# A change to a kernel

A Trainium2 kernel in raw Bass. Each change is traced through the code before it is run; then its result is given, and at the end why.

## The inputs

From the reference program:

~~~python
kernel_name = 'mk_adj_resnorm_d1_adj_512_bc9177'
_drawn_inputs = setup_inputs
def setup_inputs(seed: int = 0):
    np.random.seed(seed)
    _w = jnp.asarray
    def _rec_inputs():
        import jax
        import jax.numpy as jnp
        _gk = jax.random.key(seed)
        x = 7.22e-05 + 1 * jax.random.normal(jax.random.fold_in(_gk, 1), (16, 1024, 512), jnp.float32)
        _w = (1.0 + jnp.arange(1024, dtype=jnp.float32)) ** -0.5
        _w = _w / _w.mean()
        _pij = jnp.clip(0.00390625 * _w[:, None] * _w[None, :], 0.0, 1.0)
        _a = jax.random.uniform(jax.random.fold_in(_gk, 2), (16, 1024, 1024)) < _pij
        adj = _a.astype(jnp.int32)
        return x, adj
    x, adj = _rec_inputs()
    def _L0_gnn_setup():
        import jax, jax.numpy as jnp
        import numpy as np
        EMBED_DIM = 512
        N_HEADS = 8
        HEAD_DIM = EMBED_DIM // N_HEADS
        NEG_INF = -1000000000.0
        key = jax.random.key(seed)
        ks = jax.random.split(key, 10)
        bs, n_agents = (64, 256)
        inputs = jax.random.normal(ks[0], (bs, n_agents, EMBED_DIM), dtype=jnp.float32)
        adj = jax.random.randint(ks[1], (bs, n_agents, n_agents), 0, 2, dtype=jnp.int32)
        s = 1.0 / np.sqrt(EMBED_DIM)
        Wq = jax.random.normal(ks[2], (EMBED_DIM, EMBED_DIM), dtype=jnp.float32) * s
        Wk = jax.random.normal(ks[3], (EMBED_DIM, EMBED_DIM), dtype=jnp.float32) * s
        Wv = jax.random.normal(ks[4], (EMBED_DIM, EMBED_DIM), dtype=jnp.float32) * s
        Wo = jax.random.normal(ks[5], (EMBED_DIM, EMBED_DIM), dtype=jnp.float32) * s
        bq = jnp.zeros((EMBED_DIM,), jnp.float32)
        bk = jnp.zeros((EMBED_DIM,), jnp.float32)
        bv = jnp.zeros((EMBED_DIM,), jnp.float32)
        bo = jnp.zeros((EMBED_DIM,), jnp.float32)
        return {'inputs': inputs, 'adj': adj, 'Wq': Wq, 'bq': bq, 'Wk': Wk, 'bk': bk, 'Wv': Wv, 'bv': bv, 'Wo': Wo, 'bo': bo}
    _L0_gnn_all = _L0_gnn_setup()
    _L0_gnn_in = {k: v for k, v in _L0_gnn_all.items() if k in ('Wq', 'bq', 'Wk', 'bk', 'Wv', 'bv', 'Wo', 'bo', )}
    del _L0_gnn_all
    return {
        "x": x,
        "adj": adj,
        "L0_gnn_Wq": _L0_gnn_in["Wq"],
        "L0_gnn_bq": _L0_gnn_in["bq"],
        "L0_gnn_Wk": _L0_gnn_in["Wk"],
        "L0_gnn_bk": _L0_gnn_in["bk"],
        "L0_gnn_Wv": _L0_gnn_in["Wv"],
        "L0_gnn_bv": _L0_gnn_in["bv"],
        "L0_gnn_Wo": _L0_gnn_in["Wo"],
        "L0_gnn_bo": _L0_gnn_in["bo"],
    }
def setup_inputs(seed=0):
    import zlib
    import numpy as np
    out = dict(_drawn_inputs(seed))
    spreads = {'L0_gnn_bq': (0.0, 0.348),
     'L0_gnn_bk': (0.0, 0.8),
     'L0_gnn_bv': (0.0, 0.1),
     'L0_gnn_bo': (0.0, 0.1)}
    factors = {}
    for name, (base, spread) in spreads.items():
        noise = np.random.default_rng([zlib.crc32(name.encode()), seed]).standard_normal(out[name].shape)
        drawn = base * np.exp(spread * noise) if base else spread * noise
        out[name] = jnp.asarray(drawn.astype(out[name].dtype))
    for name, factor in factors.items():
        out[name] = (out[name] * factor).astype(out[name].dtype)
    return out
~~~

## The kernel

This version passes the check below. Parts that the changes do not touch are left out, as marked.

~~~python
import concourse.bass as bass
from concourse import mybir
from contextlib import ExitStack
F32 = mybir.dt.float32
F32R = mybir.dt.float32r
BF16 = mybir.dt.bfloat16
I32 = mybir.dt.int32
U8 = mybir.dt.uint8
ALU = mybir.AluOpType
ACT = mybir.ActivationFunctionType
P = 128
BATCH, N, D = 16, 1024, 512
HEADS = 8
HD = D // HEADS
PAIRS = HEADS // 2
KD = D // P
QT = N // P
HALF = 512
BLK = 32
KB = P // BLK
FJ = N // BLK
SCALE = HD ** -0.5
SHRINK = -2.0 ** -80
LN_EPS = 1e-5
TERMS = ((0, 0), (0, 1), (1, 0))
def until(engine, sem, r, per, count):
    if not isinstance(r, int):
        engine.wait_ge(sem, r * per + count)
    elif r * per + count > 0:
        engine.wait_ge(sem, r * per + count)
def one(b):
    return slice(b, b + 1) if isinstance(b, int) else bass.ds(b, 1)
def project(nc, xt, wq, bq, wk, bk, wv, bv, qk_all, v_all):
    ROUND = 2
    ROUNDS = BATCH // ROUND
    QK_ITEMS, V_ITEMS = 2 * PAIRS, QT // 2
    PER_HALF = QK_ITEMS + V_ITEMS
    ITEMS = 2 * PER_HALF
    BANKS = 8
    QK_RING, V_RING = 4, 2
    with ExitStack() as ctx:
        def sb(name, shape, dt):
            return ctx.enter_context(nc.sbuf_tensor(name, shape, dt))
        def sem(name):
            return ctx.enter_context(nc.semaphore(name))
# ... lines 46 to 55 left out
        bank = [ctx.enter_context(nc.psum_tensor(f"bank{n}", [P, HALF], F32)) for n in range(BANKS)]
        w_in = sem("w_in")
        bias_in = sem("bias_in")
# ... lines 59 to 65 left out
        emptied = sem("emptied")
        qk_out = [sem(f"qk_out{n}") for n in range(QK_RING)]
        v_out = [sem(f"v_out{n}") for n in range(V_RING)]
        block = ctx.enter_context(nc.Block())
        def kind(n):
            half, m = n // PER_HALF, n % PER_HALF
            if m < QK_ITEMS:
                return half, (m // PAIRS, m % PAIRS), None
            return half, None, half * V_ITEMS + m - QK_ITEMS
        def qk_count(n):
            return n // PER_HALF * QK_ITEMS + min(n % PER_HALF, QK_ITEMS)
        def v_count(n):
            return n - qk_count(n)
# ... lines 79 to 85 left out
        def _(sp):
            def load_x(r, par):
                b = r * ROUND + par
                for half in range(2):
                    cols = slice(half * HALF, (half + 1) * HALF)
                    until(sp, x_split, r, 2 * ROUND, 2 * par + half - 1)
                    sp.nop(nofuse=True)
                    sp.dma_start(x_raw[:, :, cols],
                                 xt[one(b), :, cols].rearrange("o (k p) n -> p (o k) n", p=P)
                                 ).then_inc(x_in[half], 16)
# ... lines 96 to 99 left out
            def store(r, par, n):
                b = r * ROUND + par
                half, qk, tile = kind(n)
                until(sp, emptied, r, ROUND * ITEMS, par * ITEMS + n + 1)
                sp.nop(nofuse=True)
                if qk:
                    which, pair = qk
                    ring = qk_count(n) % QK_RING
                    sp.dma_start(qk_all[one(b), pair, :, which, half * HALF:(half + 1) * HALF]
                                 .rearrange("o p n -> p (o n)"),
                                 out_qk[:, ring, :]).then_inc(qk_out[ring], 16)
                else:
                    for a in range(KB):
                        sp.dma_start(v_all[one(b), :, :, KB * tile + a, :].rearrange("o h c d -> c (o h) d"),
                                     out_v[a * BLK:(a + 1) * BLK, tile % V_RING, :].rearrange("c (h d) -> c h d", h=HEADS)
                                     ).then_inc(v_out[tile % V_RING], 16)
            def batch(r, par):
                if isinstance(r, int) and par == 0:
                    load_x(r, 0)
                    with nc.allow_non_contiguous_dma(reason="512 bias values, once"):
                        for n, v in enumerate((bq, bk)):
                            sp.dma_start(bias_qk[:, n, :], v.rearrange("(g p) -> p g", p=P)).then_inc(bias_in, 16)
                    sp.dma_start(bias_v[:, :], bv.rearrange("(a n) -> a n", a=1).to_broadcast([P, D])
                                 ).then_inc(bias_in, 16)
                    for n, w in enumerate((wq, wk, wv)):
                        load_w(n, w)
                for n in range(ITEMS):
                    if n == 1 and par == 0:
                        load_x(r, 1)
                    if n == 1 and par == 1:
                        load_x(r + 1, 0)
                    store(r, par, n)
            for par in range(ROUND):
                batch(0, par)
            with sp.Fori(1, ROUNDS - 1) as r:
# ... lines 135 to 137 left out
            for n in range(ITEMS):
                if n == 1:
                    load_x(r, 1)
                store(r, 0, n)
            for n in range(ITEMS):
                store(r, 1, n)
            for n in range(QK_RING):
                sp.wait_ge(qk_out[n], 16 + BATCH * 2 * QK_ITEMS // QK_RING * 16)
            for n in range(V_RING):
                sp.wait_ge(v_out[n], KB * 16 + BATCH * QT // V_RING * KB * 16)
        @block.tensor
        def _(pe):
            def product(out, parts):
                terms = [(a, b, k) for a, b in TERMS for k in range(KD)]
                for n, (a, b, k) in enumerate(terms):
                    lhs, rhs = parts(a, b, k)
                    last = nc.tensor.matmul(out, lhs, rhs, start=n == 0, stop=n == len(terms) - 1)
                last.then_inc(filled, 1)
            x, w = (xt_hi, xt_lo), (w_hi, w_lo)
            def batch(r, par):
                for n in range(ITEMS):
                    half, qk, tile = kind(n)
                    if n % PER_HALF == 0:
                        until(pe, x_split, r, 2 * ROUND, 2 * par + half + 1)
                    if r is 0 and par == 0 and half == 0 and n in (0, PAIRS, QK_ITEMS):
                        pe.wait_ge(w_lo_done, 1 + n // PAIRS)
                    until(pe, emptied, r, ROUND * ITEMS, par * ITEMS + n - BANKS + 1)
                    out = bank[n % BANKS][:, :]
                    if qk:
                        which, pair = qk
                        product(out, lambda i, j, k: (w[i][:, which, k, pair * P:(pair + 1) * P],
                                                      x[j][:, par, k, half * HALF:(half + 1) * HALF]))
                    else:
                        product(out, lambda i, j, k: (x[i][:, par, k, tile * P:(tile + 1) * P], w[j][:, 2, k, :]))
            all_batches(pe, batch)
        @block.scalar
        def _(act):
            def split_x(r, par, half):
                until(act, x_in[half], r, 16 * ROUND, 16 * (par + 1))
                until(act, filled, r, ROUND * ITEMS, (par - 2) * ITEMS + (half + 1) * PER_HALF)
                cols = slice(half * HALF, (half + 1) * HALF)
                nc.scalar.activation(xt_hi[:, par, :, cols], x_raw[:, :, cols], ACT.Copy).then_inc(x_hi_done, 1)
            def batch(r, par, last=False):
                if r is 0 and par == 0:
                    split_x(0, 0, 0)
                    for n in range(3):
                        act.wait_ge(w_in, 16 * (n + 1))
                        nc.scalar.activation(w_hi[:, n, :, :], w_raw[:, :, :], ACT.Copy,
                                             scale=1.0 if n else SHRINK).then_inc(w_hi_done, 1)
                        if n == 0:
                            split_x(0, 0, 1)
                    act.wait_ge(bias_in, 48)
                    nc.scalar.activation(bias_qk[:, 0, :], bias_qk[:, 0, :], ACT.Copy, scale=SHRINK
                                         ).then_inc(bias_done, 1)
                    act.wait_ge(bias_done, 1)
                for n in range(ITEMS):
                    if n % PER_HALF == 3 and not last:
                        split_x(r if par == 0 else r + 1, 1 - par, n // PER_HALF)
            for par in range(ROUND):
                batch(0, par)
            with act.Fori(1, ROUNDS - 1) as r:
                for par in range(ROUND):
                    batch(r, par)
            batch(ROUNDS - 1, 0)
            batch(ROUNDS - 1, 1, last=True)
        @block.vector
        def _(dve):
            for n in range(QK_RING):
                dve.nop().then_inc(qk_out[n], 16)
            for n in range(V_RING):
                dve.nop().then_inc(v_out[n], KB * 16)
            def split_x(r, par, half):
                until(dve, x_hi_done, r, 2 * ROUND, 2 * par + half + 1)
                cols = slice(half * HALF, (half + 1) * HALF)
                nc.vector.tensor_tensor(xt_lo[:, par, :, cols], x_raw[:, :, cols],
                                        xt_hi[:, par, :, cols].bitcast(F32), ALU.subtract).then_inc(x_split, 1)
            def empty(r, par, n):
                half, qk, tile = kind(n)
                if qk:
                    which, pair = qk
                    m = qk_count(n)
                    until(dve, qk_out[m % QK_RING], r, 16 * ROUND * 2 * QK_ITEMS // QK_RING,
                          16 + 16 * ((par * 2 * QK_ITEMS + m) // QK_RING))
                    until(dve, filled, r, ROUND * ITEMS, par * ITEMS + n + 1)
                    nc.vector.tensor_scalar(out_qk[:, m % QK_RING, :], bank[n % BANKS][:, :],
                                            bias_qk[:, which, pair:pair + 1], None, ALU.add).then_inc(emptied, 1)
                else:
                    until(dve, v_out[tile % V_RING], r, KB * 16 * ROUND * QT // V_RING,
                          KB * 16 + KB * 16 * ((par * QT + tile) // V_RING))
                    until(dve, filled, r, ROUND * ITEMS, par * ITEMS + n + 1)
                    nc.vector.tensor_tensor(out_v[:, tile % V_RING, :], bank[n % BANKS][:, :], bias_v[:, :],
                                            ALU.add).then_inc(emptied, 1)
            def batch(r, par, last=False):
                if r is 0 and par == 0:
                    split_x(0, 0, 0)
                    for n in range(3):
                        dve.wait_ge(w_hi_done, n + 1)
                        nc.vector.scalar_tensor_tensor(out=w_lo[:, n, :, :], in0=w_raw[:, :, :],
                                                       scalar=1.0 if n else SHRINK, in1=w_hi[:, n, :, :].bitcast(F32),
                                                       op0=ALU.mult, op1=ALU.subtract).then_inc(w_lo_done, 1)
                        if n == 0:
                            split_x(0, 0, 1)
                    dve.wait_ge(bias_done, 1)
                for n in range(ITEMS):
                    empty(r, par, n)
                    if n % PER_HALF == 3 and not last:
                        split_x(r if par == 0 else r + 1, 1 - par, n // PER_HALF)
            for par in range(ROUND):
                batch(0, par)
            with dve.Fori(1, ROUNDS - 1) as r:
                for par in range(ROUND):
                    batch(r, par)
            batch(ROUNDS - 1, 0)
            batch(ROUNDS - 1, 1, last=True)
def attend(nc, x, adj, wo, bo, qk_all, v_all, inv_all, out):
    FIRST, LAST = 0, BATCH - 1
    T = QT // 2
    UNITS = HEADS
    STEPS = UNITS * T
    TILES = 2 * STEPS
    PAIRED = FJ // 2
    CUTS = (0, 6, 12, 16)
    CHUNKS = len(CUTS) - 1
    PIECES = 4
    AHEAD = 2
    RING = 2
    Z_RING = 3
    TAIL = 11
    ENDS = 4
    def out_slot(o):
        return o // QT * STEPS + 39 + T * (o % QT)
    def outs_of(b, t, shift=0):
        return [o for o in range(-2 * QT, QT if b != LAST else 0)
                if out_slot(o) + shift == t and b * QT + o >= 0]
    def masks_of(b, t, shift=0):
        if b is LAST:
            return []
        return [n for n in range(QT) if min(T * n + 2, STEPS - 3) + shift == t]
    def rounds(slot):
        for t in range(-AHEAD, 0):
            slot(FIRST, 0, t)
        for b in range(BATCH):
            for t in range(STEPS + (TAIL if b == LAST else 0)):
                slot(b, b % 2, t)
    def there(b, n, per):
        return not (b is FIRST and n < 0) and not (b is LAST and n >= per)
    with ExitStack() as ctx:
        def sb(name, shape, dt):
            return ctx.enter_context(nc.sbuf_tensor(name, shape, dt))
        def sem(name):
            return ctx.enter_context(nc.semaphore(name))
        wo_hi = sb("wo_hi", [P, PAIRS, D], F32R)
        wo_lo = sb("wo_lo", [P, PAIRS, D], F32R)
        bias_pad = sb("bias_pad", [P, D], F32R)
        ones = sb("ones", [P, P], F32R)
        qk_part = sb("qk_part", [P, 2, 2, T * P + N], F32R)
        q_part, k_part = qk_part[:, :, :, 0:T * P], qk_part[:, :, :, T * P:T * P + N]
        v_block = sb("v_block", [P, FJ, HD], F32)
        adj_in = sb("adj_in", [P, N], I32)
        mask = sb("mask", [P, 2, QT, N], U8)
        prob_first = sb("prob_first", [P, RING, N], F32)
        prob_second = sb("prob_second", [P, RING, N], F32)
        neg_max = sb("neg_max", [P, RING, 2], F32)
# ... lines 301 to 305 left out
        prob_t = sb("prob_t", [P, 2, FJ, 2, T, BLK], F32)
# ... lines 307 to 325 left out
        end_z = prob_second[:, :, :].rearrange("p a n -> p (a n)").rearrange("p (o n) -> p o n", o=ENDS)
        wo_raw = att[:, 0, 0:2, :].rearrange("p a (g n) -> p (a g) n", g=2)
        bias_raw = att[:, 0, 2, 0:D]
        adj_first = prob_t[:, 1, :, :, :, :].rearrange("p j e t r -> p (j e t r)").bitcast(I32)
        score = [ctx.enter_context(nc.psum_tensor(f"score{n}", [P, N], F32)) for n in range(2)]
        mixed = ctx.enter_context(nc.psum_tensor("mixed", [P, KB, HALF], F32))
        outp = mixed[:, 0, :]
        wo_in = sem("wo_in")
        bias_in = sem("bias_o_in")
        consts = sem("consts")
        wo_hi_done = sem("wo_hi_done")
        wo_lo_done = sem("wo_lo_done")
        qk_in = [sem(f"qk_in{n}") for n in range(2)]
        qk_hi_done = sem("qk_hi_done")
        qk_lo_done = sem("qk_lo_done")
        v_in = [sem(f"v_in{n}") for n in range(CHUNKS)]
        first_in = sem("first_in")
        first_made = sem("first_made")
        adj_done = sem("adj_done")
        x_in = [sem(f"x_in{n}") for n in range(2)]
        edges_made = sem("edges_made")
# ... lines 347 to 357 left out
        halves_kept = sem("halves_kept")
# ... lines 359 to 385 left out
        block = ctx.enter_context(nc.Block())
        def rows_of(t, b, q):
            return t[one(b), q * P:(q + 1) * P, :].rearrange("o p n -> p (o n)")
        def prob(t, e):
            return (prob_second if e else prob_first)[:, t % RING, :]
# ... lines 391 to 399 left out
        def _(sp):
            def load_q(b, u):
                h = u % HEADS
                of = slice(h % 2 * HD, (h % 2 + 1) * HD)
                until(sp, scored, b, STEPS, (u - 1) * T)
                for e in range(2):
                    sp.dma_start(q_part[e * HD:(e + 1) * HD, u % 2, 1, :].bitcast(F32),
                                 qk_all[one(b + u // UNITS), h // 2, of, 0, e * T * P:(e + 1) * T * P]
                                 .rearrange("o p n -> p (o n)")).then_inc(qk_in[u % 2], 16)
            def load_k(b, u, e):
                h = u % HEADS
                rows, of = slice(e * HD, (e + 1) * HD), slice(h % 2 * HD, (h % 2 + 1) * HD)
                until(sp, scored, b, STEPS, (u - 1) * T + e)
                sp.dma_start(k_part[rows, u % 2, 1, :].bitcast(F32),
                             qk_all[one(b + u // UNITS), h // 2, of, 1, :].rearrange("o p n -> p (o n)")
                             ).then_inc(qk_in[u % 2], 16)
# ... lines 416 to 421 left out
            def inv_row(b, u):
                return inv_all[u % HEADS:u % HEADS + 1, :, :, :]
            def store_inv(b, u):
                until(sp, inv_turned, b, UNITS, u + 1)
                until(sp, att_kept, b, PAIRS, u // 2 - PAIRS + 1)
                for i in range(KB):
                    sp.dma_start(inv_row(b, u)[:, :, i, :].rearrange("o c r -> (o c) r"),
                                 inv_t[i * BLK:i * BLK + QT, :]).then_inc(inv_out, 16)
            def load_inv(b, u):
                until(sp, inv_out, b, UNITS * KB * 16, (u + 1) * KB * 16)
                until(sp, att_kept, b, PAIRS, u // 2)
                sp.dma_start(inv_b[u % 2 * HD:(u % 2 + 1) * HD, :],
                             inv_row(b, u).rearrange("o c i r -> o (c i r)").to_broadcast([HD, N])).then_inc(inv_in, 16)
            def load_adj(b, n):
                until(sp, edges_made, b, QT, n)
                sp.dma_start(adj_in[:, :], rows_of(adj, b + 1, n)).then_inc(adj_done, 16)
            def load_x(b, o):
                until(sp, ready, b, QT, o - 1)
                sp.dma_start(x_res[:, o % 2, :], rows_of(x, b + o // QT, o % QT)).then_inc(x_in[o % 2], 16)
            def store(b, o):
                until(sp, finished, b, QT, o + 1)
                m = (b * QT + o) % Z_RING
                sp.dma_start(rows_of(out, b + o // QT, o % QT), z[:, m, :]).then_inc(z_free[m], 16)
            load_q(FIRST, 0)
            for e in range(2):
                load_k(FIRST, 0, e)
            for t in range(T):
                for n in (t, t + T):
                    sp.dma_start(adj_first[:, n * N:(n + 1) * N], rows_of(adj, FIRST, n)).then_inc(first_in, 16)
                if t == 0:
                    sp.dma_start(wo_raw, wo.rearrange("(g p) n -> p g n", p=P)).then_inc(wo_in, 16)
                    sp.dma_start(bias_raw, bo.rearrange("(a n) -> a n", a=1).to_broadcast([P, D])).then_inc(bias_in, 16)
                sp.wait_ge(first_in, (t + 1) * 32)
            for c in range(CHUNKS):
                load_v(FIRST, 0, c)
            load_q(FIRST, 1)
            for e in range(2):
                load_k(FIRST, 1, e)
            def slot(b, par, t):
                for o in outs_of(b, t, 5):
                    store(b, o)
                u, c = (t - 1) // T, (t - 1) % T
                if c < CHUNKS and 0 <= u < UNITS and not (b == FIRST and u == 0):
                    load_v(b, u, c)
                u, part = (t + 6) // T, (t + 6) % T
                if part < 2 and there(b, u, UNITS) and not (b is FIRST and u < 2):
                    if part == 0:
                        load_q(b, u)
                    load_k(b, u, part)
                u = (t - 5) // T
                if (t - 5) % T == 0 and there(b, u, UNITS):
                    store_inv(b, u)
                u = (t - 7) // T
                if (t - 7) % T == 0 and there(b, u, UNITS):
                    load_inv(b, u)
                for n in masks_of(b, t, -2):
                    load_adj(b, n)
                for o in outs_of(b, t, -2):
                    load_x(b, o)
                if b == LAST and t == STEPS - 1:
                    sp.wait_ge(masked, BATCH * TILES)
                    for o in range(QT):
                        sp.dma_start(end_x[:, o, :], rows_of(x, LAST, o)).then_inc(end_x_in, 16)
# ... lines 485 to 493 left out
        def _(pool):
# ... lines 495 to 499 left out
            def make_mask(b, par, n):
                until(pool, adj_done, b, QT * 16, (n + 1) * 16)
                until(pool, masked, b, TILES, 0)
                m = mask[:, 1 - par, n, :]
                nc.gpsimd.tensor_scalar(m, adj_in[:, :], 1.0, 0.0, ALU.min, ALU.max).then_inc(edges_made, 1)
                until(pool, edges_made, b, QT, n + 1)
                nc.gpsimd.tensor_scalar(m, m, -1.0, 1.0, ALU.mult, ALU.add).then_inc(masks_made, 1)
# ... lines 507 to 518 left out
            def split_low(b, par, o):
                until(pool, att_hi_done, b, QT, o + 1)
                nc.gpsimd.tensor_tensor(att_lo[:, :, :], att_tile(par, o), att_hi[:, :, :].bitcast(F32),
                                        ALU.subtract).then_inc(att_lo_done, 1)
# ... lines 523 to 532 left out
            def finish(b, o):
# ... lines 534 to 537 left out
                until(pool, var_done, b, QT, o + 1)
                nc.gpsimd.tensor_tensor(inv_std[:, :], var_eps[:, :], half_power[:, :], ALU.pow).then_inc(std_done, 1)
                until(pool, std_done, b, QT, o + 1)
                nc.gpsimd.tensor_scalar(z[:, m, :], z[:, m, :], z_mean[:, m:m + 1], inv_std[:, :], ALU.add, ALU.mult
                                        ).then_inc(finished, 1)
            def split_qk(b, u):
                whole = qk_part[:, u % 2, 1, :]
                until(pool, qk_hi_done, b, UNITS, u + 1)
                nc.gpsimd.tensor_tensor(whole, whole.bitcast(F32), qk_part[:, u % 2, 0, :].bitcast(F32), ALU.subtract
                                        ).then_inc(qk_lo_done, 1)
            pool.wait_ge(consts, 5)
            split_qk(FIRST, 0)
            def slot(b, par, t):
                if t % T == T - 1 and there(b, t // T, UNITS):
                    invert(b, t // T)
                for o in outs_of(b, t, 3):
                    centre(b, o)
                for o in outs_of(b, t, -1):
                    split_low(b, par, o)
                for o in outs_of(b, t, 1):
                    add_x(b, o)
                if t % T == 0 and there(b, t // T + 1, UNITS):
                    split_qk(b, t // T + 1)
                for o in outs_of(b, t, 4):
                    finish(b, o)
                g = t // (2 * T) - 1
                if t % (2 * T) == T + 1 and there(b, g, PAIRS) and not (b == LAST and g == PAIRS - 1):
                    combine(b, par, g)
                for n in masks_of(b, t):
                    make_mask(b, par, n)
            rounds(slot)
            pool.wait_ge(finished, LAST * QT)
            for o in range(QT):
                pool.wait_ge(end_ready, o + 1)
                pool.wait_ge(end_finished, o)
                nc.gpsimd.tensor_scalar(var_eps[:, :], end_mean_var[:, o % ENDS, 1:2], LN_EPS, None,
                                        ALU.add).then_inc(end_var, 1)
                nc.gpsimd.tensor_scalar(neg_mean[:, :], end_mean_var[:, o % ENDS, 0:1], -1.0, None,
                                        ALU.mult).then_inc(end_var, 1)
# ... lines 577 to 579 left out
                nc.gpsimd.tensor_scalar(end_z[:, o % ENDS, :], end_z[:, o % ENDS, :], neg_mean[:, :], inv_std[:, :],
                                        ALU.add, ALU.mult).then_inc(end_finished, 1)
        @block.tensor
        def _(pe):
            def scores(b, t):
                u, s = t // T, t % T
                if s == 0:
                    until(pe, qk_lo_done, b, UNITS, u + 1)
                until(pe, masked, b, TILES, 2 * t)
                for half in range(2):
                    cols = slice(half * HALF, (half + 1) * HALF)
                    for n, (a, c) in enumerate(TERMS):
                        for e in range(2):
                            rows = slice(e * HD, (e + 1) * HD)
                            last = nc.tensor.matmul(score[e][:, cols],
                                                    q_part[rows, u % 2, a, s * P:(s + 1) * P],
                                                    k_part[rows, u % 2, c, cols],
                                                    start=n == 0, stop=n == len(TERMS) - 1)
                last.then_inc(scored, 1)
# ... lines 599 to 623 left out
                    last = nc.tensor.matmul(outp, parts[a][:, g, :], w[c][:, g, :],
                                            start=False, stop=n == len(terms) - 1)
                last.then_inc(projected, 1)
            def slot(b, par, t):
                if there(b, t + AHEAD, STEPS):
                    scores(b, t + AHEAD)
                u, c = t // T - 1, t % T
                if c < CHUNKS and there(b, u, UNITS):
                    if c == 0:
                        for o in outs_of(b, t, 1):
                            until(pe, clipped, b, QT, o + 1)
                    mix(b, u, c)
                for o in outs_of(b, t):
                    if b is LAST and o > -QT:
                        until(pe, clipped, b, QT, o)
                    project_out(b, o)
# ... lines 640 to 664 left out
        def _(act):
# ... lines 666 to 671 left out
                nc.scalar.activation(prob(t, e), prob(t, e), ACT.Exp, bias=neg_max[:, t % RING, e:e + 1], scale=-1.0,
                                     accum_out=row_sum[:, u % 2, n:n + 1]).then_inc(exped, 1)
            def high_qk(b, u):
                until(act, qk_in[u % 2], b, UNITS // 2 * 64, (u // 2 + 1) * 64)
                nc.scalar.activation(qk_part[:, u % 2, 0, :], qk_part[:, u % 2, 1, :].bitcast(F32), ACT.Copy
                                     ).then_inc(qk_hi_done, 1)
            def keep(b, par, u, odd, first):
                if odd == 0 and first:
                    if b is FIRST and u == 0:
                        act.wait_ge(wo_lo_done, 2)
                    until(act, part_mixed, b, UNITS * CHUNKS, (u + 1) * CHUNKS)
                    if u % UNITS == 0:
                        until(act, att_lo_done, b, QT, (u // UNITS - 1) * QT)
                if odd == 1 and first and u % 2 == 0:
                    until(act, odd_added, b, PAIRS, u // 2)
                i = slice(0, 1) if first else slice(1, KB)
                to = odd_part(u % HEADS) if odd else att_part(par ^ (u // UNITS & 1), u % HEADS)
                nc.scalar.activation(to[:, i], mixed_part(odd, i), ACT.Copy).then_inc(halves_kept, 1)
# ... lines 690 to 708 left out
            def end_high(g):
                if g < PAIRS - 1:
                    act.wait_ge(att_kept, LAST * PAIRS + g + 1)
                else:
                    act.wait_ge(end_kept, 1)
                nc.scalar.activation(end_hi[:, g, :], att[:, LAST % 2, g, :], ACT.Copy).then_inc(end_hi_done, 1)
            high_qk(FIRST, 0)
            act.wait_ge(wo_in, 16)
            nc.scalar.activation(wo_hi[:, :, :], wo_raw, ACT.Copy).then_inc(wo_hi_done, 1)
            act.wait_ge(bias_in, 16)
            act.wait_ge(consts, 5)
            for p in (0, BLK):
                nc.scalar.activation(bias_pad[p:p + 1, :], bias_raw[p:p + 1, :], ACT.Copy).then_inc(wo_hi_done, 1)
            def slot(b, par, t):
                if there(b, t + 1, STEPS):
                    exponential(b, t + 1, 0)
                u = t // T - 1
                keeping = t % T == CHUNKS and there(b, u, UNITS)
                if keeping:
                    keep(b, par, u, 0, True)
                    keep(b, par, u, 1, True)
                for o in outs_of(b, t, 1):
                    clip(b, o)
                if there(b, t + 1, STEPS):
                    exponential(b, t + 1, 1)
                if keeping:
                    keep(b, par, u, 0, False)
                    keep(b, par, u, 1, False)
                if t % T == 0 and there(b, t // T + 1, UNITS):
                    high_qk(b, t // T + 1)
                for o in outs_of(b, t, -1):
                    split_high(b, par, o)
                for o in outs_of(b, t, 2):
                    total(b, o)
                for o in outs_of(b, t, 3):
                    squares(b, o)
                if b == LAST and t == STEPS:
                    act.wait_ge(scored, BATCH * STEPS)
                    for g in range(PAIRS - 1):
                        end_high(g)
                if b == LAST and t == STEPS + T:
                    end_high(PAIRS - 1)
            rounds(slot)
            for o in range(QT):
                act.wait_ge(end_projected, o + 1)
                if o >= ENDS:
                    act.wait_ge(end_free[o % ENDS], 16)
                nc.scalar.activation(end_z[:, o % ENDS, :], score[o % ENDS // 2][:, o % 2 * HALF:(o % 2 + 1) * HALF],
                                     ACT.Relu).then_inc(end_clipped, 1)
        @block.vector
        def _(dve):
            for n in range(Z_RING):
                dve.nop().then_inc(z_free[n], 16)
            def first_masks(t):
                dve.wait_ge(first_in, (t + 1) * 32)
                for n in (t, t + T):
                    nc.vector.tensor_scalar(mask[:, 0, n, :], adj_first[:, n * N:(n + 1) * N], 0.0, None,
                                            ALU.is_le).then_inc(first_made, 1)
                dve.wait_ge(first_made, 2 * (t + 1))
            def mask_and_max(b, par, t, e):
                if e == 0:
                    if b is FIRST and t < T:
                        first_masks(t)
                    elif t % STEPS == 0:
                        until(dve, masks_made, b, QT, (t // STEPS - 1) * QT + QT)
                    until(dve, scored, b, STEPS, t + 1)
                until(dve, turned, b, TILES, 2 * (t - RING) + e + 1)
                nc.vector.tensor_tensor_reduce(out=prob(t, e), in0=score[e][:, :],
                                               in1=mask[:, par ^ (t // STEPS), t % T + T * e, :],
                                               scale=-SCALE / SHRINK, scalar=3e38, op0=ALU.add, op1=ALU.min,
                                               accum_out=neg_max[:, t % RING, e:e + 1]).then_inc(masked, 1)
# ... lines 780 to 791 left out
            def end_low(g):
                dve.wait_ge(end_hi_done, g + 1)
                first = slice(0, ENDS * P)
                nc.vector.tensor_tensor(end_lo[:, g, :], att[:, LAST % 2, g, first], end_hi[:, g, first].bitcast(F32),
                                        ALU.subtract).then_inc(end_lo_done, 1)
            def slot(b, par, t):
                for e in range(2):
                    if there(b, t + 1, STEPS):
                        mask_and_max(b, par, t + 1, e)
                if b is FIRST and t == -1:
                    dve.wait_ge(wo_hi_done, 3)
                    nc.vector.tensor_tensor(wo_lo[:, :, :], wo_raw, wo_hi[:, :, :].bitcast(F32),
                                            ALU.subtract).then_inc(wo_lo_done, 1)
                    nc.vector.tensor_tensor(bias_pad[BLK:BLK + 1, :], bias_raw[BLK:BLK + 1, :],
                                            bias_pad[BLK:BLK + 1, :].bitcast(F32), ALU.subtract
                                            ).then_inc(wo_lo_done, 1)
                if t >= 0 and there(b, t, STEPS):
                    turn(b, t, 1)
                if there(b, t + 1, STEPS):
                    turn(b, t + 1, 0)
                u = t // T - 1
                if t % T == 0 and there(b, u, UNITS):
                    turn_inv(b, u)
                if b == LAST and t == STEPS:
                    for g in range(PAIRS - 1):
                        end_low(g)
# ... lines 818 to 826 left out
            for o in range(QT):
# ... lines 828 to 835 left out
                dve.wait_ge(end_summed, o + 1)
                nc.vector.bn_stats(out=stats[:, :], in_=zo).then_inc(end_stat, 1)
                dve.wait_ge(end_stat, o + 1)
                nc.vector.bn_aggr(out=end_mean_var[:, o % ENDS, :], in_=stats[:, :]).then_inc(end_ready, 1)
def build(nc, x, xt, adj, wq, bq, wk, bk, wv, bv, wo, bo, out):
    qk_all = nc.dram_tensor("qk_all", (BATCH, PAIRS, P, 2, N), F32, kind="Internal").ap()
    inv_all = nc.dram_tensor("inv_all", (HEADS, QT, KB, BLK), F32, kind="Internal").ap()
    v_all = nc.dram_tensor("v_all", (BATCH, HEADS, BLK, FJ, HD), F32, kind="Internal").ap()
    project(nc, xt, wq, bq, wk, bk, wv, bv, qk_all, v_all)
    attend(nc, x, adj, wo, bo, qk_all, v_all, inv_all, out)
_INS = ['x', 'x_t', 'adj', 'L0_gnn_Wq', 'L0_gnn_bq', 'L0_gnn_Wk', 'L0_gnn_bk', 'L0_gnn_Wv', 'L0_gnn_bv',
        'L0_gnn_Wo', 'L0_gnn_bo']
def kernel(**inputs):
# ... lines 849 to 856 left out
    for name in _INS:
        a = _np.ascontiguousarray(inputs[name])
        arrays[f"in_{name}_dram"] = a
        args.append(nc.dram_tensor(f"in_{name}_dram", a.shape, _mybir.dt.from_np(a.dtype), kind="ExternalInput").ap())
    out = nc.dram_tensor("out_0_dram", (BATCH, N, D), _mybir.dt.float32, kind="ExternalOutput").ap()
# ... lines 862 to 865 left out
~~~

## The check

Each version is built for the chip and then run in the instruction-level simulator with its race detector on. The run must end, and the outputs must be finite and agree with the reference within bounds. A version can fail by a data race, a semaphore race, a deadlock, NaN or inf, wrong values, a read of memory that it has not written, or a refusal by the build. The simulator fills memory that was never written with NaN and refuses most reads of bytes that still belong to an earlier tile.

## Change 1, to the kernel above

~~~diff
--- before.py
+++ after.py
@@ -30,7 +30,7 @@
         engine.wait_ge(sem, r * per + count)
 def one(b):
     return slice(b, b + 1) if isinstance(b, int) else bass.ds(b, 1)
-def project(nc, xt, wq, bq, wk, bk, wv, bv, qk_all, v_all):
+def project(nc, xt, adj, wq, bq, wk, bk, wv, bv, qk_all, v_all, qk_part, adj_in, mask):
     ROUND = 2
     ROUNDS = BATCH // ROUND
     QK_ITEMS, V_ITEMS = 2 * PAIRS, QT // 2
@@ -66,6 +66,12 @@
         emptied = sem("emptied")
         qk_out = [sem(f"qk_out{n}") for n in range(QK_RING)]
         v_out = [sem(f"v_out{n}") for n in range(V_RING)]
+        adj_early = sem("adj_early")
+        edges_early = sem("edges_early")
+        masks_early = sem("masks_early")
+        qk_early = sem("qk_early")
+        high_early = sem("high_early")
+        low_early = sem("low_early")
         block = ctx.enter_context(nc.Block())
         def kind(n):
             half, m = n // PER_HALF, n % PER_HALF
@@ -113,6 +119,21 @@
                         sp.dma_start(v_all[one(b), :, :, KB * tile + a, :].rearrange("o h c d -> c (o h) d"),
                                      out_v[a * BLK:(a + 1) * BLK, tile % V_RING, :].rearrange("c (h d) -> c h d", h=HEADS)
                                      ).then_inc(v_out[tile % V_RING], 16)
+            def load_adj(n):
+                if n:
+                    sp.wait_ge(edges_early, n)
+                sp.dma_start(adj_in[:, :], adj[0:1, n * P:(n + 1) * P, :].rearrange("o p n -> p (o n)")
+                             ).then_inc(adj_early, 16)
+            def load_qk(u):
+                for n in range(QK_RING):
+                    sp.wait_ge(qk_out[n], 16 + 2 * QK_ITEMS // QK_RING * 16)
+                for e in range(2):
+                    rows, of = slice(e * HD, (e + 1) * HD), slice(u * HD, (u + 1) * HD)
+                    sp.dma_start(qk_part[rows, u, 1, 0:HALF].bitcast(F32),
+                                 qk_all[0:1, 0, of, 0, e * HALF:(e + 1) * HALF].rearrange("o p n -> p (o n)")
+                                 ).then_inc(qk_early, 16)
+                    sp.dma_start(qk_part[rows, u, 1, HALF:HALF + N].bitcast(F32),
+                                 qk_all[0:1, 0, of, 1, :].rearrange("o p n -> p (o n)")).then_inc(qk_early, 16)
             def batch(r, par):
                 if isinstance(r, int) and par == 0:
                     load_x(r, 0)
@@ -128,6 +149,8 @@
                         load_x(r, 1)
                     if n == 1 and par == 1:
                         load_x(r + 1, 0)
+                    if isinstance(r, int) and par == 1 and n % 3 == 2:
+                        load_adj(n // 3)
                     store(r, par, n)
             for par in range(ROUND):
                 batch(0, par)
@@ -138,13 +161,32 @@
             for n in range(ITEMS):
                 if n == 1:
                     load_x(r, 1)
+                if n == ITEMS // 2:
+                    load_qk(0)
                 store(r, 0, n)
             for n in range(ITEMS):
+                if n == 1:
+                    load_qk(1)
                 store(r, 1, n)
             for n in range(QK_RING):
                 sp.wait_ge(qk_out[n], 16 + BATCH * 2 * QK_ITEMS // QK_RING * 16)
             for n in range(V_RING):
                 sp.wait_ge(v_out[n], KB * 16 + BATCH * QT // V_RING * KB * 16)
+        @block.gpsimd
+        def _(pool):
+            for n in range(QT):
+                m = mask[:, 0, n, :]
+                pool.wait_ge(adj_early, (n + 1) * 16)
+                nc.gpsimd.tensor_scalar(m, adj_in[:, :], 1.0, 0.0, ALU.min, ALU.max).then_inc(edges_early, 1)
+                pool.wait_ge(edges_early, n + 1)
+                nc.gpsimd.tensor_scalar(m, m, -1.0, 1.0, ALU.mult, ALU.add).then_inc(masks_early, 1)
+            pool.wait_ge(masks_early, QT)
+            for u in range(2):
+                whole = qk_part[:, u, 1, :]
+                pool.wait_ge(high_early, u + 1)
+                nc.gpsimd.tensor_tensor(whole, whole.bitcast(F32), qk_part[:, u, 0, :].bitcast(F32), ALU.subtract
+                                        ).then_inc(low_early, 1)
+            pool.wait_ge(low_early, 2)
         @block.tensor
         def _(pe):
             def product(out, parts):
@@ -200,6 +242,10 @@
                     batch(r, par)
             batch(ROUNDS - 1, 0)
             batch(ROUNDS - 1, 1, last=True)
+            for u in range(2):
+                act.wait_ge(qk_early, (u + 1) * 64)
+                nc.scalar.activation(qk_part[:, u, 0, :], qk_part[:, u, 1, :].bitcast(F32), ACT.Copy
+                                     ).then_inc(high_early, 1)
         @block.vector
         def _(dve):
             for n in range(QK_RING):
@@ -249,7 +295,7 @@
                     batch(r, par)
             batch(ROUNDS - 1, 0)
             batch(ROUNDS - 1, 1, last=True)
-def attend(nc, x, adj, wo, bo, qk_all, v_all, inv_all, out):
+def attend(nc, x, adj, wo, bo, qk_all, v_all, inv_all, qk_part, adj_in, mask, out):
     FIRST, LAST = 0, BATCH - 1
     T = QT // 2
     UNITS = HEADS
@@ -263,6 +309,7 @@
     RING = 2
     Z_RING = 3
     TAIL = 11
+    MASK_SLOTS = (1, 6, 9, 11, 14, 17, 22, 25)
     ENDS = 4
     def out_slot(o):
         return o // QT * STEPS + 39 + T * (o % QT)
@@ -272,7 +319,8 @@
     def masks_of(b, t, shift=0):
         if b is LAST:
             return []
-        return [n for n in range(QT) if min(T * n + 2, STEPS - 3) + shift == t]
+        begun = b != LAST - 1
+        return [n for n in range(QT + begun) if n // QT * STEPS + MASK_SLOTS[n % QT] + shift == t]
     def rounds(slot):
         for t in range(-AHEAD, 0):
             slot(FIRST, 0, t)
@@ -290,11 +338,8 @@
         wo_lo = sb("wo_lo", [P, PAIRS, D], F32R)
         bias_pad = sb("bias_pad", [P, D], F32R)
         ones = sb("ones", [P, P], F32R)
-        qk_part = sb("qk_part", [P, 2, 2, T * P + N], F32R)
         q_part, k_part = qk_part[:, :, :, 0:T * P], qk_part[:, :, :, T * P:T * P + N]
         v_block = sb("v_block", [P, FJ, HD], F32)
-        adj_in = sb("adj_in", [P, N], I32)
-        mask = sb("mask", [P, 2, QT, N], U8)
         prob_first = sb("prob_first", [P, RING, N], F32)
         prob_second = sb("prob_second", [P, RING, N], F32)
         neg_max = sb("neg_max", [P, RING, 2], F32)
@@ -326,7 +371,6 @@
         end_z = prob_second[:, :, :].rearrange("p a n -> p (a n)").rearrange("p (o n) -> p o n", o=ENDS)
         wo_raw = att[:, 0, 0:2, :].rearrange("p a (g n) -> p (a g) n", g=2)
         bias_raw = att[:, 0, 2, 0:D]
-        adj_first = prob_t[:, 1, :, :, :, :].rearrange("p j e t r -> p (j e t r)").bitcast(I32)
         score = [ctx.enter_context(nc.psum_tensor(f"score{n}", [P, N], F32)) for n in range(2)]
         mixed = ctx.enter_context(nc.psum_tensor("mixed", [P, KB, HALF], F32))
         outp = mixed[:, 0, :]
@@ -339,8 +383,6 @@
         qk_hi_done = sem("qk_hi_done")
         qk_lo_done = sem("qk_lo_done")
         v_in = [sem(f"v_in{n}") for n in range(CHUNKS)]
-        first_in = sem("first_in")
-        first_made = sem("first_made")
         adj_done = sem("adj_done")
         x_in = [sem(f"x_in{n}") for n in range(2)]
         edges_made = sem("edges_made")
@@ -434,7 +476,7 @@
                              inv_row(b, u).rearrange("o c i r -> o (c i r)").to_broadcast([HD, N])).then_inc(inv_in, 16)
             def load_adj(b, n):
                 until(sp, edges_made, b, QT, n)
-                sp.dma_start(adj_in[:, :], rows_of(adj, b + 1, n)).then_inc(adj_done, 16)
+                sp.dma_start(adj_in[:, :], rows_of(adj, b + 1 + n // QT, n % QT)).then_inc(adj_done, 16)
             def load_x(b, o):
                 until(sp, ready, b, QT, o - 1)
                 sp.dma_start(x_res[:, o % 2, :], rows_of(x, b + o // QT, o % QT)).then_inc(x_in[o % 2], 16)
@@ -442,21 +484,10 @@
                 until(sp, finished, b, QT, o + 1)
                 m = (b * QT + o) % Z_RING
                 sp.dma_start(rows_of(out, b + o // QT, o % QT), z[:, m, :]).then_inc(z_free[m], 16)
-            load_q(FIRST, 0)
-            for e in range(2):
-                load_k(FIRST, 0, e)
-            for t in range(T):
-                for n in (t, t + T):
-                    sp.dma_start(adj_first[:, n * N:(n + 1) * N], rows_of(adj, FIRST, n)).then_inc(first_in, 16)
-                if t == 0:
-                    sp.dma_start(wo_raw, wo.rearrange("(g p) n -> p g n", p=P)).then_inc(wo_in, 16)
-                    sp.dma_start(bias_raw, bo.rearrange("(a n) -> a n", a=1).to_broadcast([P, D])).then_inc(bias_in, 16)
-                sp.wait_ge(first_in, (t + 1) * 32)
+            sp.dma_start(wo_raw, wo.rearrange("(g p) n -> p g n", p=P)).then_inc(wo_in, 16)
+            sp.dma_start(bias_raw, bo.rearrange("(a n) -> a n", a=1).to_broadcast([P, D])).then_inc(bias_in, 16)
             for c in range(CHUNKS):
                 load_v(FIRST, 0, c)
-            load_q(FIRST, 1)
-            for e in range(2):
-                load_k(FIRST, 1, e)
             def slot(b, par, t):
                 for o in outs_of(b, t, 5):
                     store(b, o)
@@ -542,11 +573,17 @@
                                         ).then_inc(finished, 1)
             def split_qk(b, u):
                 whole = qk_part[:, u % 2, 1, :]
-                until(pool, qk_hi_done, b, UNITS, u + 1)
+                until(pool, qk_hi_done, b, UNITS, u - 1)
                 nc.gpsimd.tensor_tensor(whole, whole.bitcast(F32), qk_part[:, u % 2, 0, :].bitcast(F32), ALU.subtract
                                         ).then_inc(qk_lo_done, 1)
             pool.wait_ge(consts, 5)
-            split_qk(FIRST, 0)
+            pool.wait_ge(wo_hi_done, 3)
+            nc.gpsimd.tensor_tensor(wo_lo[:, :, :], wo_raw, wo_hi[:, :, :].bitcast(F32), ALU.subtract
+                                    ).then_inc(wo_lo_done, 1)
+            pool.wait_ge(wo_lo_done, 1)
+            nc.gpsimd.tensor_tensor(bias_pad[BLK:BLK + 1, :], bias_raw[BLK:BLK + 1, :],
+                                    bias_pad[BLK:BLK + 1, :].bitcast(F32), ALU.subtract).then_inc(wo_lo_done, 1)
+            pool.wait_ge(wo_lo_done, 2)
             def slot(b, par, t):
                 if t % T == T - 1 and there(b, t // T, UNITS):
                     invert(b, t // T)
@@ -556,7 +593,7 @@
                     split_low(b, par, o)
                 for o in outs_of(b, t, 1):
                     add_x(b, o)
-                if t % T == 0 and there(b, t // T + 1, UNITS):
+                if t % T == 0 and there(b, t // T + 1, UNITS) and not (b == FIRST and t == 0):
                     split_qk(b, t // T + 1)
                 for o in outs_of(b, t, 4):
                     finish(b, o)
@@ -564,7 +601,8 @@
                 if t % (2 * T) == T + 1 and there(b, g, PAIRS) and not (b == LAST and g == PAIRS - 1):
                     combine(b, par, g)
                 for n in masks_of(b, t):
-                    make_mask(b, par, n)
+                    if n < QT:
+                        make_mask(b, par, n)
             rounds(slot)
             pool.wait_ge(finished, LAST * QT)
             for o in range(QT):
@@ -584,7 +622,7 @@
             def scores(b, t):
                 u, s = t // T, t % T
                 if s == 0:
-                    until(pe, qk_lo_done, b, UNITS, u + 1)
+                    until(pe, qk_lo_done, b, UNITS, u - 1)
                 until(pe, masked, b, TILES, 2 * t)
                 for half in range(2):
                     cols = slice(half * HALF, (half + 1) * HALF)
@@ -624,6 +662,9 @@
                     last = nc.tensor.matmul(outp, parts[a][:, g, :], w[c][:, g, :],
                                             start=False, stop=n == len(terms) - 1)
                 last.then_inc(projected, 1)
+            def fill():
+                for n in range(len(TERMS) * PAIRS):
+                    nc.tensor.matmul(outp, ones[:, :], bias_pad[:, :], start=True, stop=True)
             def slot(b, par, t):
                 if there(b, t + AHEAD, STEPS):
                     scores(b, t + AHEAD)
@@ -633,6 +674,12 @@
                         for o in outs_of(b, t, 1):
                             until(pe, clipped, b, QT, o + 1)
                     mix(b, u, c)
+                if b == FIRST and t >= 0 and t % T == CHUNKS:
+                    if t == CHUNKS:
+                        pe.wait_ge(consts, 5)
+                        pe.wait_ge(wo_lo_done, 2)
+                    until(pe, halves_kept, b, PIECES * UNITS, PIECES * (t // T - 1) + 2)
+                    fill()
                 for o in outs_of(b, t):
                     if b is LAST and o > -QT:
                         until(pe, clipped, b, QT, o)
@@ -672,7 +719,7 @@
                 nc.scalar.activation(prob(t, e), prob(t, e), ACT.Exp, bias=neg_max[:, t % RING, e:e + 1], scale=-1.0,
                                      accum_out=row_sum[:, u % 2, n:n + 1]).then_inc(exped, 1)
             def high_qk(b, u):
-                until(act, qk_in[u % 2], b, UNITS // 2 * 64, (u // 2 + 1) * 64)
+                until(act, qk_in[u % 2], b, UNITS // 2 * 64, u // 2 * 64)
                 nc.scalar.activation(qk_part[:, u % 2, 0, :], qk_part[:, u % 2, 1, :].bitcast(F32), ACT.Copy
                                      ).then_inc(qk_hi_done, 1)
             def keep(b, par, u, odd, first):
@@ -712,7 +759,6 @@
                 else:
                     act.wait_ge(end_kept, 1)
                 nc.scalar.activation(end_hi[:, g, :], att[:, LAST % 2, g, :], ACT.Copy).then_inc(end_hi_done, 1)
-            high_qk(FIRST, 0)
             act.wait_ge(wo_in, 16)
             nc.scalar.activation(wo_hi[:, :, :], wo_raw, ACT.Copy).then_inc(wo_hi_done, 1)
             act.wait_ge(bias_in, 16)
@@ -734,7 +780,7 @@
                 if keeping:
                     keep(b, par, u, 0, False)
                     keep(b, par, u, 1, False)
-                if t % T == 0 and there(b, t // T + 1, UNITS):
+                if t % T == 0 and there(b, t // T + 1, UNITS) and not (b == FIRST and t == 0):
                     high_qk(b, t // T + 1)
                 for o in outs_of(b, t, -1):
                     split_high(b, par, o)
@@ -759,17 +805,9 @@
         def _(dve):
             for n in range(Z_RING):
                 dve.nop().then_inc(z_free[n], 16)
-            def first_masks(t):
-                dve.wait_ge(first_in, (t + 1) * 32)
-                for n in (t, t + T):
-                    nc.vector.tensor_scalar(mask[:, 0, n, :], adj_first[:, n * N:(n + 1) * N], 0.0, None,
-                                            ALU.is_le).then_inc(first_made, 1)
-                dve.wait_ge(first_made, 2 * (t + 1))
             def mask_and_max(b, par, t, e):
                 if e == 0:
-                    if b is FIRST and t < T:
-                        first_masks(t)
-                    elif t % STEPS == 0:
+                    if t % STEPS == 0:
                         until(dve, masks_made, b, QT, (t // STEPS - 1) * QT + QT)
                     until(dve, scored, b, STEPS, t + 1)
                 until(dve, turned, b, TILES, 2 * (t - RING) + e + 1)
@@ -798,13 +836,6 @@
                 for e in range(2):
                     if there(b, t + 1, STEPS):
                         mask_and_max(b, par, t + 1, e)
-                if b is FIRST and t == -1:
-                    dve.wait_ge(wo_hi_done, 3)
-                    nc.vector.tensor_tensor(wo_lo[:, :, :], wo_raw, wo_hi[:, :, :].bitcast(F32),
-                                            ALU.subtract).then_inc(wo_lo_done, 1)
-                    nc.vector.tensor_tensor(bias_pad[BLK:BLK + 1, :], bias_raw[BLK:BLK + 1, :],
-                                            bias_pad[BLK:BLK + 1, :].bitcast(F32), ALU.subtract
-                                            ).then_inc(wo_lo_done, 1)
                 if t >= 0 and there(b, t, STEPS):
                     turn(b, t, 1)
                 if there(b, t + 1, STEPS):
@@ -841,8 +872,12 @@
     qk_all = nc.dram_tensor("qk_all", (BATCH, PAIRS, P, 2, N), F32, kind="Internal").ap()
     inv_all = nc.dram_tensor("inv_all", (HEADS, QT, KB, BLK), F32, kind="Internal").ap()
     v_all = nc.dram_tensor("v_all", (BATCH, HEADS, BLK, FJ, HD), F32, kind="Internal").ap()
-    project(nc, xt, wq, bq, wk, bk, wv, bv, qk_all, v_all)
-    attend(nc, x, adj, wo, bo, qk_all, v_all, inv_all, out)
+    with ExitStack() as ctx:
+        qk_part = ctx.enter_context(nc.sbuf_tensor("qk_part", [P, 2, 2, HALF + N], F32R))
+        adj_in = ctx.enter_context(nc.sbuf_tensor("adj_in", [P, N], I32))
+        mask = ctx.enter_context(nc.sbuf_tensor("mask", [P, 2, QT, N], U8))
+        project(nc, xt, adj, wq, bq, wk, bk, wv, bv, qk_all, v_all, qk_part, adj_in, mask)
+        attend(nc, x, adj, wo, bo, qk_all, v_all, inv_all, qk_part, adj_in, mask, out)
 _INS = ['x', 'x_t', 'adj', 'L0_gnn_Wq', 'L0_gnn_bq', 'L0_gnn_Wk', 'L0_gnn_bk', 'L0_gnn_Wv', 'L0_gnn_bv',
         'L0_gnn_Wo', 'L0_gnn_bo']
 def kernel(**inputs):
~~~

### Trace

1. Hunks in order.
- `project` signature: gains `adj`, `qk_part`, `adj_in`, `mask`.
- Six new semaphores: `adj_early`, `edges_early`, `masks_early`, `qk_early`, `high_early`, `low_early`.
- SP in `project`: `load_adj(n)` into `adj_in`, `load_qk(u)` into `qk_part[:, u, 1, :]`, with calls in the first round and the last round.
- New gpsimd block in `project`: masks into `mask[:, 0]`, low parts into `qk_part[:, u, 1, :]`.
- Scalar in `project`: high parts into `qk_part[:, u, 0, :]`.
- `attend`: `MASK_SLOTS`, `masks_of` with `begun`, `load_adj` row index; allocations, `adj_first`, `first_in` and `first_made` removed.
- SP prologue of `attend`: loads of units 0 and 1 and of the first adjacency removed.
- Pool in `attend`: counts shifted by two units, `wo_lo` and the `bias_pad` subtraction moved in from Vector.
- PE: `qk_lo_done` count, `fill()` on `outp`.
- Scalar and Vector: `qk_in` count, prologue and `first_masks` removed.
- `build`: three tensors allocated around both phases.

2. Space. The moved tensors take 2*2*1536*4 = 24576, 4096 and 2*8*1024 = 16384 bytes per partition, 45056 in all, now also live during `project`. The allocations there are in omitted lines. The operand indices imply roughly 150 KiB (`xt_hi` and `xt_lo` 32 KiB each, `w_hi` and `w_lo` 24 KiB each, `x_raw` 16, `w_raw` 8, the rings 12, biases about 2), so about 194 KiB. The Trainium skill gives about 208 KiB usable on SBUF. No refusal follows.

3. Early adjacency. ITEMS is 24, and `n % 3 == 2` holds for 2, 5, ..., 23, giving `load_adj(0..7)`, only in `batch(0, 1)` because inside `Fori` `r` is not an int. Can a load overwrite `adj_in` before its reader? `load_adj(n)` has `sp.wait_ge(edges_early, n)`, and `edges_early` is incremented by the op that reads `adj_in`. The same chain means one adjacency DMA is in flight at a time, so `wait_ge(adj_early, (n + 1) * 16)` has one way to be met. The second mask op waits `edges_early >= n + 1` before reading `m`, which covers the GpSimd cores. Values: adj > 0 gives 0, else 1, as `is_le` gave. Closed.

4. What `load_qk` reads. `qk_out[n]` starts with 16 from the nop; a batch has 16 qk items over 4 slots, adding 4*16 = 64. The wait is 16 + 16//4*16 = 80, exactly batch 0. A ring slot is refilled only after its previous store has been waited for, so the count is unambiguous. The rows `u*64:(u+1)*64` of pair 0, q at columns 0:512 and k at 512:1536, match `load_q` and `load_k` for heads 0 and 1. The data is sound at issue.

5. Who waits for those loads? Each `load_qk(u)` issues four DMAs, every one with `.then_inc(qk_early, 16)`: 64 for u = 0, 64 for u = 1, on one semaphore. Scalar does `act.wait_ge(qk_early, (u + 1) * 64)`, so 64 guards unit 0 and 128 guards unit 1. Can increments from unit 1 satisfy the 64?
- `load_qk(0)` is issued at n = 12 of batch 14, `load_qk(1)` at n = 1 of batch 15.
- Between them SP executes `store(r, 0, 12..23)` and `store(r, 1, 0)`, each waiting on `emptied`. `load_qk(1)` itself waits only on `qk_out >= 80`, long true.
- `emptied` comes from Vector, which depends on `filled`, `qk_out` and `v_out`. None of these is raised by a unit-0 `qk_part` load, and SP never waits on `qk_early`.
- Scalar's wait comes after `batch(ROUNDS - 1, 1, last=True)`, and nothing holds unit 1's issue until that wait passes.

So eight DMAs may be outstanding. Three complete loads of unit 0 plus one of unit 1 make 48 + 16 = 64, and Scalar would copy a `qk_part[:, 0, 1, :]` whose fourth piece has not landed. Would one queue order them? The Trainium skill on DMA says completion is not FIFO per issuing engine, and describes exactly this mixing when two DMAs in flight share one semaphore. The distance of thirteen stores makes the event unlikely in time but gives no ordering edge. The wait for 128 is sound, since it is the full total; the wait for 64 is not. This is a semaphore race.

6. Does passing code contain an equivalent construction? The printed `first_in` loop had `sp.wait_ge(first_in, (t + 1) * 32)` before the next two loads, `qk_in` was split by `u % 2`, and `bias_in` is waited only at its total 48. None of them lets a later group enter an earlier wait, so the finding of step 5 stands.

7. Attend's mask schedule. STEPS is 32. For b = 0, loads fall at t = -1, 4, 7, 9, 12, 15, 20, 23 and, for n = 8, at 31, which reads row 0 of batch b + 2. For b = 1 the n = 0 slot -1 does not occur, so that n = 8 load replaces it. b = 14 has no n = 8. The load at slot 9 (n = 3) waits for `edges_made` from `make_mask(2)`, Pool's slot 9, whose own data loaded at slot 7; no output item falls in Pool's slot 9, so no cycle shows. `make_mask` waits `masked >= 64*b`, and Vector waits `masks_made >= 8*(b + 1)` at t = 32, after slot 25. Consistent.

8. Shifted qk counts. Unit 2 is now the first split in `attend`: `qk_hi_done` 1, `qk_lo_done` 1, and `scores` waits u - 1 = 1. Batch 1 unit 0 waits 8 - 1 = 7, met by units 2 to 8. `high_qk` for unit 2 waits 64, the first group on `qk_in[0]`. The skip at t = 0 drops unit 1 on both engines. Agreement.

9. `fill()`. At t = 3 the `halves_kept` count is -2, hence no wait; at t = 7 it is 2, after both first pieces that read bank 0. It writes bank 0 only, with `start=True`, and the next `mix` follows on PE. The omitted body of `mix` decides its own start. `ones` and `bias_pad` are behind `consts >= 5` and `wo_lo_done >= 2`.

10. Moved `wo_lo`. Pool waits `wo_hi_done >= 3`, operands are SBUF, and `keep` still waits `wo_lo_done >= 2` before writing over `wo_raw`. Nothing opens there.

11. Weighing. Step 5 is the sole fault: the 64 wait on `qk_early` can be met by different increments under any schedule the ordering permits, in the first phase, before any result of `attend`. A detector judging order rather than luck should report it. The forecast is a semaphore race; an unordered read of `qk_part` is the sibling description of the same fault.

Verdict before the run: it fails with a semaphore race (chance of passing: 10 in 100).

### Result

The version passed the check. It also gave the right result on a Trainium2 chip.

## Why change 1 passed

A near version failed with a data race:

~~~text
RaceCondition: Single-core race (core 0)
READ(bias_pad) without proper synchronization with prior op WRITE(bias_pad) which is Pool instruction #24, but this READ is only synchronized with Pool instructions through #23.
Prior Instruction I-8041 :  PL Memset out=[dt.float32@bias_pad_set:[[512, 128], [1, 512]]] mode=Const constant=0  update:S[consts]++1
Current Instruction I-11246 :  PE Matmult out=[dt.float32@mixed_set:[[2048, 128], [1, 512]]] in=[dt.float32r@bias_pad_set:[[512, 128], [1, 512]], dt.float32r@ones_set:[[128, 128], [1, 128]]] start_tensor_calc=True stop_tensor_calc=True tile_size=(128, 128) tile_position=(0, 0) 
~~~

From that version to this one:

~~~diff
--- before.py
+++ after.py
@@ -675,6 +675,7 @@
                             until(pe, clipped, b, QT, o + 1)
                     mix(b, u, c)
-                if b == FIRST and t % T == CHUNKS:
+                if b == FIRST and t >= 0 and t % T == CHUNKS:
                     if t == CHUNKS:
+                        pe.wait_ge(consts, 5)
                         pe.wait_ge(wo_lo_done, 2)
                     until(pe, halves_kept, b, PIECES * UNITS, PIECES * (t // T - 1) + 2)
~~~

The near version shows the clearest place to break: `fill()`. `rounds` calls slots from -AHEAD = -2, and Python gives -1 % 4 = 3 = CHUNKS, so `if b == FIRST and t % T == CHUNKS` also fired at t = -1. The only wait there that follows the constants sat under `if t == CHUNKS`, that is t = 3, and the `halves_kept` count was negative. PE therefore read `bias_pad` with nothing ordering it after Pool's memset: I-11246 against I-8041, "only synchronized with Pool instructions through #23". The message does not name the slot, but it must be t = -1: from t = 3 on, PE has waited for `wo_lo_done >= 2`, which Pool raises after its own `pool.wait_ge(consts, 5)`, so it would be synchronised past #23.

`t >= 0` removes that trip. The first `fill()` is then at t = 3, behind `pe.wait_ge(consts, 5)` and `pe.wait_ge(wo_lo_done, 2)`. Whether either line alone suffices was not run. The deciding rule is in the message: a read needs a synchronised path from the write.

The shared `qk_early` wait at 64 passed the simulator and the chip. SP issues `load_qk(1)` after the `emptied` wait of `store(r, 1, 0)`, and Vector raises that count only after `qk_out[0]` shows every earlier store of ring slot 0 complete, those at n = 12 and n = 16 of batch 14 included. SP issued these two stores after `load_qk(0)`, and the Trainium skill says that a DMA's semaphore increment lands only after every earlier write from the same SDMA engine. The loads span 64 rows and the stores 128, so both use all 16 engines, and unit 0 has landed before unit 1 is issued. How the simulator orders such DMAs is not printed.

The trace in hindsight. Step 5 missed an edge. Its "So eight DMAs may be outstanding" and "gives no ordering edge" are false: `qk_out[0]` leads through `emptied` to the issue of `load_qk(1)`, and the last stores it counts follow `load_qk(0)` on the same 16 engines. Its "the wait for 64 is not" and "This is a semaphore race" fall with them, as does step 6's "the finding of step 5 stands", and step 11 assumed "A detector judging order rather than luck should report it". Nothing printed says how the checker treats DMAs issued in turn by one engine. Step 11's "under any schedule the ordering permits" is also false: that chain keeps unit 1's increments behind unit 0's.

Step 9 started `fill()` at t = 3 without testing the slots before zero. `range(-AHEAD, 0)` with -1 % 4 = 3 shows what `t >= 0` is for, and the step left that guard unmentioned. Its counts -2 and 2 are right, as are the 80 in step 4 and the 7 in step 8. The passing version keeps the step 5 pattern.

To carry over. When work is added to a slot function that also runs at negative slots, evaluate each modulo guard at those slots and name the wait that covers that trip. Before a shared DMA count is called a race, follow every wait that stands before the later group's issue: a completed store issued after the first group, on the same engines, can close the gap.
